# A change to a kernel

A Trainium2 kernel in raw Bass. Each change is traced through the code before it is run; then its result is given, and at the end why.

## The inputs

From the reference program:

~~~python
kernel_name = 'mk_prb_d4_jaxref_r8_6cdce6'
~~~

The reference program's inputs, by name, type and shape:

~~~text
L0_attn_x: float32 [2, 512, 256]
L0_attn_q_kernel: float32 [256, 256]
L0_attn_k_kernel: float32 [256, 64]
L0_attn_v_kernel: float32 [256, 64]
L0_attn_out_kernel: float32 [256, 256]
L0_ffn_router_w: float32 [256, 8]
L0_ffn_w1: float32 [8, 256, 512]
L0_ffn_v1: float32 [8, 256, 512]
L0_ffn_w2: float32 [8, 512, 256]
L1_attn_wq: float32 [256, 256]
L1_attn_bq: float32 [256]
L1_attn_wk: float32 [256, 256]
L1_attn_bk: float32 [256]
L1_attn_wv: float32 [256, 256]
L1_attn_bv: float32 [256]
L1_attn_wo: float32 [256, 256]
L1_attn_bo: float32 [256]
L1_ffn_SU_ug: float32 [256]
L1_ffn_SU_dp: float32 [1024]
L1_ffn_Wscale_ug: float32 [2048]
L1_ffn_Wscale_dp: float32 [256]
L1_ffn_W_up: float32 [1024, 256]
L1_ffn_W_gate: float32 [1024, 256]
L1_ffn_W_down: float32 [256, 1024]
L2_attn_Wq: float32 [256, 256]
L2_attn_bq: float32 [256]
L2_attn_Wk: float32 [256, 256]
L2_attn_bk: float32 [256]
L2_attn_Wv: float32 [256, 256]
L2_attn_bv: float32 [256]
L2_attn_Wo: float32 [256, 256]
L2_attn_bo: float32 [256]
L2_ffn_Wg: float32 [8, 256]
L2_ffn_W1: float32 [8, 128, 256]
L2_ffn_W2: float32 [8, 256, 128]
L2_ffn_W3: float32 [8, 128, 256]
L2_ffn_bias: float32 [8]
L3_attn_W_qkvz: float32 [256, 12288]
L3_attn_W_ba: float32 [256, 64]
L3_attn_conv_kernel: float32 [4, 1, 8192]
L3_attn_A_log: float32 [32]
L3_attn_dt_bias: float32 [32]
L3_attn_norm_weight: float32 [128]
L3_attn_W_out: float32 [4096, 256]
L3_ffn_lut: float32 [16]
L3_ffn_gate_idx: int32 [688, 256]
L3_ffn_up_idx: int32 [688, 256]
L3_ffn_down_idx: int32 [256, 688]
~~~

## The kernel

This version passes the check below. Parts that the changes do not touch are left out, as marked.

~~~python
from contextlib import ExitStack
import numpy as np
import concourse.bass as bass
from concourse import mybir
F32 = mybir.dt.float32
I32 = mybir.dt.int32
U32 = mybir.dt.uint32
ALU = mybir.AluOpType
ACT = mybir.ActivationFunctionType
AX = mybir.AxisListType
P = 128
B, T, C = 2, 512, 256
N = B * T
KC = C // P
TT = N // P
NH, HD = 16, 16
HP = 32
HG = P // HP
NG = NH // HG
BANK = 512
class Stage:
    stale = []
    def __init__(self, nc, name):
        self.nc, self.name, self.ctx, self.sem_ctx, self.sems = nc, name, ExitStack(), ExitStack(), []
# ... lines 25 to 39 left out
    def sem(self, name):
        self.sems.append(self.sem_ctx.enter_context(self.nc.semaphore(f"{self.name}_{name}")))
        return self.sems[-1]
def layer_norm(nc, name, ps, x, xn, mean_of, ident, ahead=None):
    with Stage(nc, name) as s:
# ... lines 45 to 51 left out
        ST = T // P
        with nc.Block() as block:
# ... lines 54 to 59 left out
            def _(pe):
# ... lines 61 to 72 left out
                for b in range(B):
                    pe.wait_ge(rstd_ready, b + 1)
                    for q in range(ST):
                        tt = b * ST + q
# ... lines 77 to 80 left out
            def _(dve):
# ... lines 82 to 92 left out
                for b in range(B):
                    dve.wait_ge(spread, b + 1)
                    dve.wait_ge(squared, KC * (b + 1))
                    for k in range(KC):
                        part = slice(b * T, (b + 1) * T)
                        dve.tensor_tensor(xn[:, k, part], xn[:, k, part], ps[:, 2 * B + b, :],
                                          ALU.mult).then_inc(normed, 1)
            @block.scalar
            def _(act):
                for b in range(B):
                    for k in range(KC):
                        act.wait_ge(centred, KC * b + k + 1)
                        part = slice(b * T, (b + 1) * T)
                        act.activation(square[:, k, part], xn[:, k, part],
# ... lines 107 to 113 left out
E_ALL = 8
TOP = 2
SLOT_TILES = 2 * N // P + E_ALL - 1
ROW = C + 4
class Look:
    def __init__(self, s, d, weights, first, entries, buf=None):
        self.weights, self.first, self.d = weights, first, d
        buf = buf or s.buf
        self.index_in = buf("index_in", [P, LOOKED], I32)
        self.table, self.entry = buf("table", [P, LUT]), buf("entry", [P, LUT])
        self.term = buf("term", [P, 2, LOOKED // 4])
        self.t_loaded, self.summed, self.term_ready = s.sem("t_loaded"), s.sem("summed"), s.sem("term_ready")
        self.units = 4 * entries
# ... lines 127 to 135 left out
    def unit(self, dve, n, done, e):
        q = n % 4
        part = slice(q * LOOKED // 4, (q + 1) * LOOKED // 4)
        dve.tensor_scalar(self.term[:, n % 2, :], self.index_in[:, part], self.entry[:, bass.ds(e, 1)],
                          self.table[:, bass.ds(e, 1)], ALU.is_equal, ALU.mult).then_inc(self.term_ready, 1)
        dve.wait_ge(self.term_ready, done + 1)
        dve.wait_ge(self.summed, done + 1)
# ... lines 143 to 153 stand in the diff
        self.strict, self.ones = s.buf("strict", [P, P]), s.buf("ones", [P, P])
        self.limit, self.segment = s.buf("limit", [P, E_ALL]), s.buf("segment", [P, E_ALL * TT])
        self.tile_no = s.buf("tile_no", [P, SLOT_TILES])
        self.choice, self.prob = s.buf("choice", [P, TT, E_ALL]), s.buf("prob", [P, TT, E_ALL])
        self.best, self.where = s.buf("best", [P, TT, 8]), s.buf("where", [P, TT, 8], U32)
        self.index, self.also = s.buf("index", [P, TT, 8]), s.buf("also", [P, TT, E_ALL])
        self.pick, self.part = s.buf("pick", [P, TOP, TT, E_ALL]), s.buf("part", [P, TOP, TT, E_ALL])
        self.taken = s.buf("taken", [P, TT, E_ALL])
        self.share, self.norm = s.buf("share", [P, TOP, TT]), s.buf("norm", [P, TT])
        self.count, self.upto = s.buf("count", [P, E_ALL, TT]), s.buf("upto", [P, E_ALL, TT])
        self.over, self.tiles = s.buf("over", [P, E_ALL, E_ALL]), s.buf("tiles", [P, E_ALL])
        self.ends, self.starts = s.buf("ends", [P, E_ALL]), s.buf("starts", [P, E_ALL])
        self.slot, self.slots_f = s.buf("slot", [P, TT, E_ALL]), s.buf("slots_f", [P, TOP, TT])
        self.slots = s.buf("slots", [P, TOP, TT], U32)
        self.past, self.of_tile = s.buf("past", [P, SLOT_TILES, E_ALL]), s.buf("of_tile", [P, SLOT_TILES])
        self.expert = s.buf("expert", [P, SLOT_TILES], I32)
        self.row = s.buf("row", [P, TOP, TT, ROW])
        (self.w_loaded, self.r_loaded, self.filled, self.logits_ready, self.r_step, self.prob_ready) = (
            s.sem("r_w_loaded"), s.sem("r_loaded"), s.sem("r_filled"), s.sem("logits_ready"), s.sem("r_step"),
            s.sem("prob_ready"))
        (self.ranks_ready, self.rows_psum, self.row_ready, self.scattered) = (
            s.sem("ranks_ready"), s.sem("rows_psum"), s.sem("row_ready"), whole.sem(name + "_scattered"))
        self.landed = whole.sem(name + "_landed")
# ... lines 177 to 181 left out
    def load_rest(self, sp):
        d = self.d
        sp.dma_start(self.order[:, :, :], d["order"]).then_inc(self.r_loaded, 16)
        sp.dma_start(self.strict[:, :], d["strict"]).then_inc(self.r_loaded, 16)
        sp.dma_start(self.ones[:, :], d["ones"]).then_inc(self.r_loaded, 16)
        sp.dma_start(self.limit[:, :], d["limit"]).then_inc(self.r_loaded, 16)
# ... lines 188 to 201 stand in the diff
        pe.wait_ge(self.w_loaded, 16)
        for tt in range(TT):
            for k in range(KC):
                mm = pe.matmul(ps[:, bank, tt * E_ALL:(tt + 1) * E_ALL], xn[:, k, tt * P:(tt + 1) * P],
                               self.wr[:, k, :], start=k == 0, stop=k == KC - 1)
        mm.then_inc(self.logits_ready, 1)
    def turn_rows(self, pe, ps, bank, xn, ident, p):
        if p >= 2:
            pe.wait_ge(self.row_ready, p - 1)
        for tt in (2 * p, 2 * p + 1):
            for k in range(KC):
                at = tt % 2 * C + k * P
                mm = pe.transpose(ps[:, bank, at:at + P], xn[:, k, tt * P:(tt + 1) * P], ident[:, :])
        mm.then_inc(self.rows_psum, 1)
    def ranks(self, pe, ps, bank):
        pe.wait_ge(self.r_step, 8)
        pe.matmul(ps[:, bank, 64:128], self.strict[:, :], self.taken[:, :, :].rearrange("p t e -> p (t e)"),
                  start=True, stop=True)
        pe.matmul(ps[:, bank, 128:192], self.ones[:, :], self.taken[:, :, :].rearrange("p t e -> p (t e)"),
                  start=True, stop=True).then_inc(self.ranks_ready, 1)
    def weigh(self, act, ps, bank):
        if self.by_sigmoid:
# ... lines 224 to 229 left out
    def take_rows(self, act, ps, bank, p):
        act.wait_ge(self.rows_psum, p + 1)
        of = ps[:, bank, :].rearrange("p (t c) -> p t c", c=C)
        act.activation(self.row[:, :, 2 * p:2 * p + 2, 0:C], of.unsqueeze(1).broadcast_to([P, TOP, 2, C]),
                       ACT.Copy).then_inc(self.row_ready, 1)
    def choose(self, dve, ps, bank):
        step = self.r_step
        dve.wait_ge(self.r_loaded, self.loaded())
        dve.wait_ge(self.logits_ready, 1)
        logits = ps[:, bank, 0:TT * E_ALL].rearrange("p (t e) -> p t e", e=E_ALL)
        if self.by_sigmoid:
            dve.wait_ge(self.prob_ready, 1)
            dve.tensor_tensor(self.choice[:, :, :], self.prob[:, :, :],
                              self.bias[:, :].unsqueeze(1).broadcast_to([P, TT, E_ALL]), ALU.add).then_inc(step, 1)
# ... lines 244 to 246 left out
        for tt in range(TT):
            last = dve.max(self.best[:, tt, :], self.choice[:, tt, :])
        last.then_inc(step, 1)
        dve.wait_ge(step, 2)
        for tt in range(TT):
            last = dve.max_index(self.where[:, tt, :], self.best[:, tt, :], self.choice[:, tt, :])
        last.then_inc(step, 1)
        dve.wait_ge(step, 3)
        dve.tensor_tensor(self.also[:, :, :], self.choice[:, :, :],
                          self.best[:, :, 0:1].broadcast_to([P, TT, E_ALL]), ALU.subtract).then_inc(step, 1)
        dve.tensor_copy(self.index[:, :, :], self.where[:, :, :]).then_inc(step, 1)
        dve.wait_ge(step, 5)
        for k in range(TOP):
            dve.tensor_tensor(self.pick[:, k, :, :], self.order[:, :, :],
                              self.index[:, :, k:k + 1].broadcast_to([P, TT, E_ALL]), ALU.is_equal).then_inc(step, 1)
# ... lines 262 to 264 left out
    def share_out(self, dve):
# ... lines 266 to 268 left out
        dve.tensor_tensor(self.part[:, :, :, :], self.pick[:, :, :, :],
                          self.prob[:, :, :].unsqueeze(1).broadcast_to([P, TOP, TT, E_ALL]),
# ... lines 271 to 274 left out
        dve.tensor_tensor(self.norm[:, :], self.share[:, 0, :], self.share[:, 1, :], ALU.add).then_inc(step, 1)
        dve.wait_ge(step, 11)
        dve.reciprocal(self.norm[:, :], self.norm[:, :]).then_inc(step, 1)
        dve.wait_ge(step, 12)
        dve.tensor_tensor(self.row[:, :, :, C], self.share[:, :, :],
                          self.norm[:, :].unsqueeze(1).broadcast_to([P, TOP, TT]), ALU.mult).then_inc(step, 1)
    def place(self, dve, ps, bank):
# ... lines 282 to 290 left out
        dve.tensor_tensor(self.over[:, :, :], self.upto[:, :, TT - 1:TT].broadcast_to([P, E_ALL, E_ALL]),
                          self.limit[:, :].unsqueeze(1).broadcast_to([P, E_ALL, E_ALL]), ALU.is_gt).then_inc(step, 1)
# ... lines 293 to 301 left out
        dve.scalar_tensor_tensor(self.count[:, :, :], self.starts[:, :].unsqueeze(2).broadcast_to([P, E_ALL, TT]),
# ... lines 303 to 307 left out
        dve.tensor_tensor(self.part[:, :, :, :], self.pick[:, :, :, :],
                          self.slot[:, :, :].unsqueeze(1).broadcast_to([P, TOP, TT, E_ALL]),
# ... lines 310 to 313 left out
        dve.tensor_copy(self.slots[:, :, :], self.slots_f[:, :, :]).then_inc(step, 1)
        dve.tensor_tensor(self.past[:, :, :], self.tile_no[:, :].unsqueeze(2).broadcast_to([P, SLOT_TILES, E_ALL]),
                          self.ends[:, :].unsqueeze(1).broadcast_to([P, SLOT_TILES, E_ALL]),
# ... lines 317 to 319 left out
        dve.wait_ge(step, 27)
        dve.tensor_scalar(self.expert[:, :], self.of_tile[:, :], float(E_ALL - 1), None, ALU.min).then_inc(step, 1)
# ... lines 322 to 329 stand in the diff
                                    self.row[:, k, tt, :], None).then_inc(self.scattered, 16)
LUT = 16
WIDE = 688
WF = -(-WIDE // P)
# ... lines 334 to 341 stand in the diff
        E_ROW = 2 * KC * FF + FT * C
        arena = -(-nc.sbuf_base // 64) * 64
# ... lines 344 to 359 left out
        xs = at("xs", [P, XS, ROW], 129.25)
# ... lines 361 to 363 left out
        look = Look(s, d, looked_up, 0, LUT // 2, lambda name, shape, dtype=F32: at(
            name, shape, {"index_in": 96, "term": 113, "table": 149.5, "entry": 149.625}[name], dtype))
        q_loaded, k_loaded, o_loaded, filled = (
            s.sem("q_loaded"), s.sem("k_loaded"), s.sem("o_loaded"), s.sem("filled"))
# ... lines 368 to 379 left out
        xs_loaded = [s.sem(f"xs_loaded{v}") for v in range(XS)]
# ... lines 381 to 383 left out
        gt_psum, gt_ready, y_psum, y_ready, landed = (
            s.sem("gt_psum"), s.sem("gt_ready"), s.sem("y_psum"), s.sem("y_ready"), route.landed)
        total_loaded, total_psum, sums_added = s.sem("total_loaded"), s.sem("total_psum"), s.sem("sums_added")
        NT = 2 * B * NG
        ST = T // P
# ... lines 389 to 391 left out
        V_BANK, ROUTE_BANK, SWAP_BANK, MIXED_BANK = 3, 7, 4, 6
# ... lines 393 to 397 left out
        TILES = SLOT_TILES
# ... lines 399 to 411 left out
        with nc.Block() as block:
            @block.sync
            def _(sp):
# ... lines 415 to 425 left out
                PARTS = ((0, "f0_w1", KC), (KC * FF, "f0_w3", KC), (2 * KC * FF, "f0_w2", FT))
                def load_part(e, j):
                    first, name, parts = PARTS[j]
                    sp.dma_start(w[:, e, first:first + KC * FF].rearrange("p (k n) -> p k n", n=KC * FF // parts),
                                 d[name][e, :, :].rearrange("(k p) n -> p k n", p=P)).then_inc(w_loaded[e], 16)
                def load_rows(i):
                    if i >= XS:
                        sp.wait_ge(landed, 16 * (i - XS + 1))
                    sp.dma_start(xs[:, i % XS, :], route.rows[i * P:(i + 1) * P, :]).then_inc(xs_loaded[i % XS], 16)
# ... lines 435 to 438 left out
                sp.wait_ge(route.scattered, 16 * TOP * TT)
# ... lines 440 to 450 left out
                sp.wait_ge(landed, 16 * TILES)
# ... lines 452 to 456 left out
            def _(pe):
# ... lines 458 to 494 left out
                def scores(gr):
# ... lines 496 to 502 left out
                    for j in range(HG):
                        rows = slice(j * HP, (j + 1) * HP)
                        pe.matmul(ps[:, score_bank[HG * gr + j], :], qk[rows, i, 1, st * P:(st + 1) * P],
                                  qk[rows, i, 0, :], start=True, stop=True).then_inc(score_ready, 1)
# ... lines 507 to 527 left out
                def turn_x(i):
                    pe.wait_ge(xs_loaded[i % XS], 16 * (i // XS + 1))
# ... lines 530 to 561 left out
                def down(i, e):
# ... lines 563 to 565 left out
                    else:
                        pe.wait_ge(y_ready, i - 1)
# ... lines 568 to 636 left out
                pe.wait_ge(gated_ready, TILES)
# ... lines 638 to 645 left out
            def _(act):
                def take_std(r):
                    act.wait_ge(rms_ready, r + 1)
                    if r == 0:
                        act.wait_ge(filled, 2)
# ... lines 651 to 689 left out
                def take_y(i):
# ... lines 691 to 693 left out
                    act.activation(y[:, i % 2, :], ps[:, Y + i % 2, 0:C], ACT.Copy,
                                   scale=xs[:, i % XS, C:C + 1]).then_inc(y_ready, 1)
# ... lines 696 to 706 left out
            def _(pool):
# ... lines 708 to 733 left out
                for tt in range(TT):
                    pool.wait_ge(probs_used, HG * (4 + 3 * tt))
                    route.scatter(pool, tt)
                for i in range(TILES):
                    pool.wait_ge(y_ready, i + 1)
# ... lines 739 to 744 left out
            def _(dve):
                dve.memset(eps[:, :], 1e-6).then_inc(filled, 1)
                dve.memset(values[:, :, :], 1.0).then_inc(filled, 1)
                look.clear(dve)
                route.choose(dve, ps, ROUTE_BANK)
                dve.wait_ge(filled, 2)
                dve.wait_ge(v_ready, 1)
                for b in range(B):
                    for g in range(NG):
                        first = (b * NG + g) * ST
# ... lines 755 to 819 left out
                for i in range(TILES):
# ... lines 821 to 823 left out
                    while units * (TILES - LOOK_FROM) < look.units * (i + 1 - LOOK_FROM):
                        look.unit(dve, units, units, units // 4)
                        units += 1
                for b in range(B):
                    for m in range(KC):
# ... lines 829 to 835 stand in the diff
        wv, wo = s.buf("wv", [P, KC, C]), s.buf("wo", [P, NG, C])
        bq, bk, bo = s.buf("bq", [P, NG]), s.buf("bk", [P, NG]), s.buf("bo", [P, KC])
# ... lines 838 to 840 left out
        sums_of, ident, floor = s.buf("sums_of", [P, P]), s.buf("ident", [P, P]), s.buf("floor", [P, P])
        above = s.buf("above", [P, P])
        qk_loaded, v_loaded, loaded = s.sem("qk_loaded"), s.sem("v_loaded"), s.sem("loaded")
        def load(sp):
# ... lines 845 to 848 left out
            for to, of in ((floor, "floor"), (ident, "ident"), (above, "above")):
# ... lines 850 to 855 left out
        norm(load)
# ... lines 857 to 874 left out
        ST = T // P
# ... lines 876 to 878 left out
        SETS, RING = 3, 6
        Q_BANK, K_BANK = 6, 7
        TOP_ROW = HD + 2
        def pair(n):
# ... lines 883 to 885 left out
        with nc.Block() as block:
# ... lines 887 to 892 left out
            def _(pe):
# ... lines 894 to 911 left out
                def project_v(t):
# ... lines 913 to 915 left out
                    for half in range(2):
                        tt = 2 * t + half
# ... lines 918 to 922 left out
                def row_scores(u):
# ... lines 924 to 929 left out
                    for n in (2 * u, 2 * u + 1):
                        for c in range(2):
                            j = n % 2 * 2 + c
                            rows = slice(j * HP, (j + 1) * HP)
# ... lines 934 to 946 left out
                def scores(u):
# ... lines 948 to 957 left out
                    for n in (2 * u, 2 * u + 1):
                        for c in range(2):
                            j = n % 2 * 2 + c
                            rows = slice(j * HP, (j + 1) * HP)
# ... lines 962 to 1104 left out
            def _(dve):
# ... lines 1106 to 1108 left out
                def row_top(n):
                    i, qt, half = pair(n)
# ... lines 1111 to 1115 left out
                    dve.tensor_tensor(own, own, above[:, :].unsqueeze(1).broadcast_to([P, 2, P]),
# ... lines 1117 to 1128 left out
                for n in range(ALL_UNITS):
                    i, kt, half = pair(n)
                    dve.wait_ge(score_psum, n + 1)
                    at = ps[:, banks(ALL_UNITS + n), 0:P]
                    dve.tensor_tensor(at, at, floor[:, :].unsqueeze(1).broadcast_to([P, 2, P]),
# ... lines 1134 to 1142 left out
                for b in range(B):
                    for m in range(KC):
                        dve.wait_ge(out_psum, b * KC + m + 1)
# ... lines 1146 to 1156 stand in the diff
        def load(sp):
            route.load_first(sp)
            sp.dma_start(w[:, :, :, :], d["a2_w"].rearrange("q (k p) n -> p q k n", p=P)).then_inc(loaded, 16)
            sp.dma_start(bias[:, :, :], d["a2_bias"]).then_inc(loaded, 16)
# ... lines 1161 to 1166 stand in the diff
        val = s.buf("val", [P, KC * B, T])
        total = s.buf("total", [P, KC * B, T])
        XS, DEEP = 6, 3
# ... lines 1170 to 1176 stand in the diff
            s.sem("phi_ready"), s.sem("val_ready"), s.sem("kv_ready"), s.sem("total_ready"),
            s.sem("ctx_ready"), s.sem("out_ready"), s.sem("added"))
        xs_loaded = [s.sem(f"xs_loaded{v}") for v in range(XS)]
# ... lines 1180 to 1187 stand in the diff
        RING, ROW_BANK, ROUTE_BANK = 5, 5, 7
        OUT_BANK = (0, 1, 5, 6)
        XT, H, GT, Y = (2, 3), (4, 7), (0, 1), (5, 6)
        TILES = SLOT_TILES
        def tile(t):
            return KINDS[t // (KC * B)], t // B % KC, t % B
        with nc.Block() as block:
            @block.sync
            def _(sp):
# ... lines 1197 to 1199 left out
                            "e p n -> p e n")).then_inc(e_loaded, 16)
                sp.dma_start(w_down[:, :, :], d["f2_w2"].rearrange("e p n -> p e n")).then_inc(e_loaded, 16)
# ... lines 1202 to 1224 stand in the diff
                    if t >= RING:
                        done = t - RING + 1
                        pe.wait_ge(relu_ready, min(done, 2 * KC * B))
                        if done > 2 * KC * B:
                            pe.wait_ge(val_ready, done - 2 * KC * B)
                    for k in range(KC):
# ... lines 1231 to 1238 stand in the diff
                    if b:
                        pe.wait_ge(route.row_ready, TT // 2)
# ... lines 1241 to 1245 left out
                def turn_x(i):
                    pe.wait_ge(xs_loaded[i % XS], 16 * (i // XS + 1))
                    if i >= 2:
                        pe.wait_ge(xt_ready, i - 1)
                    for k in range(KC):
                        mm = pe.transpose(ps[:, XT[i % 2], k * P:(k + 1) * P], xs[:, i % XS, k * P:(k + 1) * P],
                                          ident[:, :])
                    mm.then_inc(xt_psum, 1)
                def up(i, e):
# ... lines 1255 to 1259 left out
                    for k in range(KC):
                        mm = pe.matmul(ps[:, H[i % 2], 0:2 * FF], xt[:, i % DEEP, k, :], w_up[:, bass.ds(e, 1), k, :],
                                       start=k == 0, stop=k == KC - 1)
                    mm.then_inc(h_psum, 1)
                def turn_gated(i):
# ... lines 1265 to 1269 left out
                    pe.transpose(ps[:, GT[i % 2], 0:P], gated[:, i % DEEP, :], ident[:, :]).then_inc(gt_psum, 1)
                def down(i, e):
# ... lines 1272 to 1274 left out
                    else:
                        pe.wait_ge(y_ready, i - 1)
                    pe.matmul(ps[:, Y[i % 2], 0:C], gt[:, i % DEEP, :], w_down[:, bass.ds(e, 1), :],
# ... lines 1278 to 1290 left out
                for i in range(-1, TILES + 1):
                    if i + 1 < TILES:
                        expert[i + 1] = expert_of(i + 1)
                        up(i + 1, expert[i + 1])
                    if 2 <= i + 3 < TILES:
                        turn_x(i + 3)
                    if 0 <= i < TILES:
# ... lines 1298 to 1300 left out
                def turn_sums(b):
                    for m in range(KC):
                        for q in range(TT // B):
                            tt = b * TT // B + q
                            pe.wait_ge(both_added, tt // 2 + 1)
                            mm = pe.transpose(ps[:, XT[m] if b == 0 else H[m], q * P:(q + 1) * P],
                                              got[:, 0, tt, m * P:(m + 1) * P], ident[:, :])
                        mm.then_inc(sum_psum, 1)
                pe.wait_ge(xt_ready, TILES)
                turn_sums(0)
                pe.wait_ge(gated_ready, TILES)
                turn_sums(1)
            @block.scalar
            def _(act):
                route.weigh(act, ps, ROUTE_BANK)
# ... lines 1316 to 1338 left out
                    if i >= 2:
                        act.wait_ge(gated_ready, i - 1)
                    act.activation(act_h[:, i % 2, :], ps[:, H[i % 2], 0:FF], ACT.Silu).then_inc(silu_ready, 1)
# ... lines 1342 to 1348 stand in the diff
                take_x(1)
                for i in range(-1, TILES + 1):
                    if i + 1 < TILES:
                        silu(i + 1)
                    if 2 <= i + 3 < TILES:
                        take_x(i + 3)
                    if 0 <= i - 1:
                        take_y(i - 1)
            @block.gpsimd
# ... lines 1358 to 1369 stand in the diff
                route.choose(dve, ps, ROUTE_BANK)
                route.share_out(dve)
                route.place(dve, ps, ROUTE_BANK)
# ... lines 1373 to 1379 left out
                dve.wait_ge(filled, 1)
# ... lines 1381 to 1414 left out
                for i in range(TILES + 1):
                    if i < TILES:
                        gate(i)
# ... lines 1418 to 1424 stand in the diff
                    if pair % 2:
                        b = pair // 2
# ... lines 1427 to 1431 left out
class HadamardWeights:
    INTER = 1024
    def __init__(self, s, d):
        FT = self.INTER // P
        self.d = d
        self.gate, self.up = s.buf("w_gate", [P, KC, self.INTER]), s.buf("w_up", [P, KC, self.INTER])
        self.raw, self.mid = s.buf("w_raw", [P, FT, C]), s.buf("w_mid", [P, FT, C])
        self.had = s.buf("had", [P, P])
        self.su_ug, self.su_dp = s.buf("su_ug", [P, KC]), s.buf("su_dp", [P, FT])
        self.sc_up, self.sc_gate, self.sc_dp = (
            s.buf("sc_up", [P, FT]), s.buf("sc_gate", [P, FT]), s.buf("sc_dp", [P, KC]))
        self.small, self.w_loaded, self.down_loaded = s.sem("small"), s.sem("w_loaded"), s.sem("down_loaded")
        self.w_step = s.sem("w_step")
    def load(self, sp):
        d = self.d
        for to, of in ((self.su_ug, "f1_su_ug"), (self.had, "hadamard"), (self.su_dp, "f1_su_dp"),
                       (self.sc_up, "f1_sc_up"), (self.sc_gate, "f1_sc_gate"), (self.sc_dp, "f1_sc_dp")):
            sp.dma_start(to[:, :], d[of]).then_inc(self.small, 16)
        sp.dma_start(self.raw[:, :, :], d["f1_w_down"].rearrange("(f p) n -> p f n", p=P)).then_inc(self.down_loaded, 16)
        for to, of in ((self.gate, "f1_w_gate"), (self.up, "f1_w_up")):
# ... lines 1452 to 1454 left out
        for n, (of, to) in enumerate(((self.raw, self.mid), (self.mid, self.raw), (self.raw, self.mid))):
# ... lines 1456 to 1462 left out
def hadamard_layer(nc, s, ps, d, x, xn, looked_up, weights):
    INTER = 1024
    FT = INTER // P
# ... lines 1466 to 1470 left out
    signed, mixed = s.buf("signed", [P, KC, N]), s.buf("mixed", [P, KC, N])
    xh = s.buf("xh", [P, KC, N])
    act_h, gated = s.buf("act_h", [P, 2, T]), s.buf("gated", [P, 4, T])
    look = Look(s, d, looked_up, LUT // 2, LUT // 2)
# ... lines 1475 to 1479 left out
    TILES = FT * B
    with nc.Block() as block:
# ... lines 1482 to 1537 left out
        def _(dve):
# ... lines 1539 to 1557 left out
            for b in range(B):
                dve.wait_ge(down_done, TILES - B + b + 1)
# ... lines 1560 to 1563 left out
KH, VPK = 16, 2
VH = KH * VPK
TAPS = 4
CH = T // P
PR = B * VPK
def delta_and_looked_up(nc, ps, d, x, xn, norm, looked_up):
# ... lines 1570 to 1575 left out
    SB = 16
    NB = P // SB
# ... lines 1578 to 1581 left out
    t_dram = nc.dram_tensor("a3_t_dram", (2, P, 2, PR, SB), F32).ap()
    g_dram = nc.dram_tensor("a3_g_dram", (TT * VH, P), F32).ap()
    with Stage(nc, "a3") as s:
# ... lines 1585 to 1587 left out
        ident, upto, strict, floor = (s.buf(n, [P, P]) for n in ("ident", "upto", "strict", "floor"))
# ... lines 1589 to 1634 left out
        sums, var, rstd = s.buf("sums", [P, PR]), s.buf("var", [P, PR]), s.buf("rstd", [P, PR])
# ... lines 1636 to 1642 left out
        (filled,) = sems("filled")
# ... lines 1644 to 1686 left out
        def gate(kind, w, r):
            tt, vh = r // VPK * CH + w % CH, w // CH * VPK + r % VPK
# ... lines 1689 to 1708 left out
        with nc.Block() as block:
            @block.sync
            def _(sp):
                def load_gates(w):
# ... lines 1713 to 1716 left out
                    rows = g_dram.rearrange("(b c n) t -> c b n t", b=B, c=CH)[c, :, VPK * h:VPK * (h + 1), :]
                    sp.dma_start(gc_rows[:, w % 2, :, :].rearrange("p (b v) t -> p b v t", b=B),
                                 rows.partition_broadcast(P)).then_inc(gc_loaded[w % 2], 16)
# ... lines 1720 to 1737 left out
                def gather(w):
                    sp.wait_ge(sub_done, w + 1)
                    rows = t_dram[w % 2].rearrange("(b j) k r c -> b j k r c", b=NB)
# ... lines 1741 to 1784 left out
            def _(pe):
# ... lines 1786 to 1793 left out
                def project_z(g, n, to):
                    if n == 0:
                        pe.wait_ge(wz_loaded, 16 * g + 16)
                    for i in range(2):
                        tt = 2 * n + i
# ... lines 1799 to 1821 left out
                def make_scores(w):
                    before = parts_of(w - 3)
                    if before:
                        wait_part(pe, before[len(before) // 2 * 2 - 1])
# ... lines 1826 to 1978 left out
                def f_raise(t):
                    f, b, rows = f_tile(t)
# ... lines 1981 to 1997 left out
                def f_lower(t):
                    f, b, rows = f_tile(t)
# ... lines 2000 to 2098 left out
            def _(act):
# ... lines 2100 to 2157 left out
                def square(w):
# ... lines 2159 to 2161 left out
                    for r in range(PR):
                        act.activation(sq[:, r, :], xf[:, r, :], ACT.Square,
                                       accum_out=sums[:, r:r + 1]).then_inc(sq_ready, 1)
# ... lines 2165 to 2169 left out
                def f_silu(t):
                    f, b, rows = f_tile(t)
# ... lines 2172 to 2258 left out
            def _(pool):
                pool.memset(half[:, :], -0.5).then_inc(filled, 1)
                pool.wait_ge(filled, 1)
# ... lines 2262 to 2274 left out
                def substitute(w):
# ... lines 2276 to 2279 left out
                    rows = l16[:, w % 2, :].rearrange("p (j i) -> p j i", j=SB)
# ... lines 2281 to 2303 left out
            def _(dve):
                def convolve(g, i, j):
                    mt = order(g)[i]
                    tap = taps[:, g, mt * TAPS + j:mt * TAPS + j + 1]
                    rows, to = raw[:, mt, :, j:j + T], qkv[:, g % 2, mt, :, :]
                    if j == 0:
# ... lines 2310 to 2312 left out
                        dve.tensor_scalar(to, rows, tap, None, ALU.mult).then_inc(conv_step, 1)
# ... lines 2314 to 2396 left out
                def reduce(w):
# ... lines 2398 to 2400 left out
                    dve.tensor_scalar(var[:, :], sums[:, :], 1.0 / P, 1e-6, ALU.mult, ALU.add).then_inc(var_ready, 1)
# ... lines 2402 to 2407 left out
                def f_mul(t):
                    f, b, rows = f_tile(t)
# ... lines 2410 to 2413 left out
                    dve.tensor_tensor(f_gated[t % 4][0:rows, :], act_h[t % 2][0:rows, :],
                                      ps[0:rows, f_bank(t, 1), :], ALU.mult).then_inc(gated_ready, 1)
# ... lines 2416 to 2528 left out
def _heads_padded(w, copies=1):
    k = w.shape[0]
    out = np.zeros((k, w.shape[1] // HD * copies, HP), np.float32)
    out[:, :, :HD] = np.repeat(w.reshape(k, -1, HD), copies, axis=1)
    return np.ascontiguousarray(out.reshape(k, -1))
def _blocks(m):
    return m.reshape(-1, P, m.shape[1]).transpose(1, 0, 2).reshape(P, -1)
def _row_ends(tokens):
    ends = np.zeros(tokens.shape + (ROW - C - 1,), np.int32)
    ends[..., 0] = tokens
    return ends.view(np.float32)
def _constants():
    f = np.float32
    half = HD // 2
    frac = np.arange(0, HD, 2, dtype=f) / f(HD)
    inv = (f(1.0) / (f(10000.0) ** frac)).astype(f)
    ang = np.arange(T, dtype=f)[:, None] * inv[None, :]
    rope = np.zeros((P, 2, T), f)
    turn = np.zeros((P, P), f)
    sums_of = np.zeros((P, P), f)
# ... lines 2549 to 2563 left out
    slope, place = np.zeros((P, NG), f), np.zeros((P, T), f)
    for p in range(HD, P, HP):
        slope[p] = f(HD ** 0.5) * slopes[p // HP::HG]
        place[p] = np.arange(T) - T // 2
        place[p + 2] = -1.0
    return {
# ... lines 2570 to 2573 left out
        "ident": np.eye(P, dtype=f), "hadamard": had,
        "entry": np.tile(np.arange(LUT, dtype=f), (P, 1)),
        "slope": slope, "place": place,
        "ident32": np.tile(np.eye(HP, dtype=f), (P // HP, 1)),
        "ident16": np.tile(np.eye(HP // 2, dtype=f).reshape(1, -1), (HP, 1)),
        "side": np.repeat(np.tile(np.repeat(np.eye(2, dtype=f), HP // 2, axis=0), (P // HP, 1))[:, :, None],
                          HP // 2, axis=2),
        "above": np.where(np.tril(np.ones((P, P), bool)), f(0), f(-1e30)).astype(f),
        "order": np.tile(np.arange(E_ALL, dtype=f), (P, TT, 1)),
# ... lines 2583 to 2590 stand in the diff
    a["x_t"] = i["L0_attn_x"].reshape(N, C).T
    a["a0_wq"] = _heads_padded(i["L0_attn_q_kernel"])
    a["a0_wk"] = _heads_padded(i["L0_attn_k_kernel"], HG)
    a["a0_wv"] = i["L0_attn_v_kernel"]
    a["a0_wo"] = _heads_padded(i["L0_attn_out_kernel"].T).T
    def columns(v):
        return v.reshape(-1, P).T
# ... lines 2598 to 2604 left out
    a["a2_w"] = np.stack([i["L2_attn_W" + c].T for c in "qkv"])
    a["a2_bias"] = np.stack([columns(i["L2_attn_b" + c]) for c in "qkv"], axis=1)
# ... lines 2607 to 2617 left out
    down = np.zeros((WF * P, C), np.int32)
    down[:WIDE] = i["L3_ffn_down_idx"].T
    a["f3_index"] = np.concatenate(
        [_blocks(i["L3_ffn_gate_idx"].T), _blocks(i["L3_ffn_up_idx"].T), _blocks(down)], axis=1)
    a["f3_lut"] = i["L3_ffn_lut"]
    a["a3_w"] = i["L3_attn_W_qkvz"].reshape(C, KH, 6 * P).transpose(1, 0, 2)
    a["a3_wo"] = i["L3_attn_W_out"].reshape(KH, VPK * P, C)
    a["a3_w_ba"] = i["L3_attn_W_ba"].reshape(C, KH, 2, VPK).transpose(0, 2, 1, 3).reshape(C, 2 * VH)
    taps = i["L3_attn_conv_kernel"].reshape(TAPS, -1)
    q_taps, k_taps = (t.reshape(TAPS, KH, 1, P) for t in (taps[:, :KH * P], taps[:, KH * P:2 * KH * P]))
    by_head = np.concatenate([q_taps, k_taps, taps[:, 2 * KH * P:].reshape(TAPS, KH, VPK, P)], axis=2)
    a["a3_taps"] = by_head.transpose(3, 1, 2, 0).reshape(P, KH, 4 * TAPS)
# ... lines 2630 to 2633 left out
def build(nc, d, stages=ALL):
    with Stage(nc, "all") as s:
        x, xn, mean_of = s.buf("x", [P, KC, N]), s.buf("xn", [P, KC, N]), s.buf("mean_of", [P, P])
        ident = s.buf("ident", [P, P])
        looked_up = s.buf("looked_up", [P, LOOKED])
        ps = s.ctx.enter_context(nc.psum_tensor("ps", [P, 8, BANK], F32))
        arrived = s.sem("arrived")
        with nc.Block() as block:
            @block.sync
            def _(sp):
                sp.dma_start(x[:, :, :], d["x_t"].rearrange("(k p) t -> p k t", p=P)).then_inc(arrived, 16)
                sp.dma_start(mean_of[:, :], d["mean_of"]).then_inc(arrived, 16)
                sp.dma_start(ident[:, :], d["ident"]).then_inc(arrived, 16)
                sp.wait_ge(arrived, 48)
# ... lines 2648 to 2654 stand in the diff
            with Stage(nc, "f1") as h:
                weights = HadamardWeights(h, d)
# ... lines 2657 to 2663 stand in the diff
    import concourse.bacc as bacc
    from concourse.bass_utils import run_bass_kernel_spmd
    nc = bacc.Bacc("TRN2", target_bir_lowering=False, num_devices=1)
    arrays = _arrays({k: np.asarray(v) for k, v in inputs.items()})
    d = {k: nc.dram_tensor(f"in_{k}", v.shape, mybir.dt.from_np(v.dtype), kind="ExternalInput").ap()
         for k, v in arrays.items()}
    d["out_t"] = nc.dram_tensor("out_t", (C, N), F32, kind="ExternalOutput").ap()
    build(nc, d)
    r = run_bass_kernel_spmd(nc, [{f"in_{k}": v for k, v in arrays.items()}], core_ids=[0])
    return np.ascontiguousarray(r.results[0]["out_t"].T).reshape(B, T, C)
~~~

## The check

Each version is built for the chip and then run in the instruction-level simulator with its race detector on. The run must end, and the outputs must be finite and agree with the reference within bounds. A version can fail by a data race, a semaphore race, a deadlock, NaN or inf, wrong values, a read of memory that it has not written, or a refusal by the build. The simulator fills memory that was never written with NaN and refuses most reads of bytes that still belong to an earlier tile.

## Change 1, to the kernel above

~~~diff
--- before.py
+++ after.py
@@ -143,11 +143,11 @@
         dve.tensor_tensor(self.weights[:, part], self.weights[:, part], self.term[:, n % 2, :],
                           ALU.add).then_inc(self.summed, 1)
 class Routing:
-    def __init__(self, nc, s, whole, d, name, by_sigmoid, rows=None):
-        self.name, self.d, self.by_sigmoid = name, d, by_sigmoid
-        self.taken_over = rows is not None
-        self.rows = rows if self.taken_over else nc.dram_tensor(name + "_rows", (SLOT_TILES * P, ROW), F32).ap()
-        self.sums = None if self.taken_over else nc.dram_tensor(name + "_sums", (N + P, C), F32).ap()
+    def __init__(self, nc, s, whole, d, name, by_sigmoid, apart):
+        self.name, self.d, self.by_sigmoid, self.apart = name, d, by_sigmoid, apart
+        self.places = TOP * N if apart else N
+        self.rows = nc.dram_tensor(name + "_rows", (SLOT_TILES * P, ROW), F32).ap()
+        self.sums = nc.dram_tensor(name + "_sums", (self.places + P, C), F32).ap()
         self.wr = s.buf("wr", [P, KC, E_ALL])
         self.bias = s.buf("expert_bias", [P, E_ALL])
         self.order = s.buf("order", [P, TT, E_ALL])
@@ -188,14 +188,16 @@
         sp.dma_start(self.segment[:, :], d["segment"]).then_inc(self.r_loaded, 16)
         sp.dma_start(self.tile_no[:, :], d["tile_no"]).then_inc(self.r_loaded, 16)
         for k in range(TOP):
-            sp.dma_start(self.row[:, k, :, C + 1:], d["token"]).then_inc(self.r_loaded, 16)
+            sp.dma_start(self.row[:, k, :, C + 1:], d["token"][k if self.apart else 0]).then_inc(self.r_loaded, 16)
         if self.by_sigmoid:
             sp.dma_start(self.bias[:, :], d[self.name + "_bias"].partition_broadcast(P)).then_inc(self.r_loaded, 16)
     def fill(self, sp):
+        blank = self.d["blank"][1 if self.apart else 0]
         sp.dma_start(self.rows.rearrange("(i p) w -> p i w", p=P),
-                     self.d["blank"].unsqueeze(1).broadcast_to([P, SLOT_TILES, ROW])).then_inc(self.filled, 16)
-        sp.dma_start(self.sums.rearrange("(i p) w -> p i w", p=P),
-                     self.d["blank"][:, 0:C].unsqueeze(1).broadcast_to([P, N // P + 1, C])).then_inc(self.filled, 16)
+                     blank.unsqueeze(1).broadcast_to([P, SLOT_TILES, ROW])).then_inc(self.filled, 16)
+        if not self.apart:
+            sp.dma_start(self.sums.rearrange("(i p) w -> p i w", p=P),
+                         blank[:, 0:C].unsqueeze(1).broadcast_to([P, N // P + 1, C])).then_inc(self.filled, 16)
     def loaded(self):
         return 16 * (self.RESTS + self.by_sigmoid)
     def logits(self, pe, ps, bank, xn):
@@ -322,8 +324,7 @@
     def scatter(self, pool, tt):
         if tt == 0:
             pool.wait_ge(self.row_ready, TT // 2)
-            if not self.taken_over:
-                pool.wait_ge(self.filled, 2 * 16)
+            pool.wait_ge(self.filled, 16 if self.apart else 2 * 16)
             pool.wait_ge(self.r_step, self.SLOTS)
         for k in range(TOP):
             pool.indirect_dma_start(self.rows, bass.IndirectOffsetOnAxis(self.slots[:, k, tt:tt + 1], 0),
@@ -334,8 +335,7 @@
 LOOKED = 2 * KC * WIDE + WF * C
 def rope_and_experts(nc, whole, ps, d, x, xn, ident, looked_up):
     with Stage(nc, "a0") as s:
-        route = Routing(nc, s, whole, d, "f0", False)
-        rows = route.rows
+        route = Routing(nc, s, whole, d, "f0", False, False)
         FF = 512
         FT = FF // P
         XS = 4
@@ -829,7 +829,6 @@
                         dve.wait_ge(total_psum, b * KC + m + 1)
                         to = x[:, m, b * T:(b + 1) * T]
                         dve.tensor_tensor(to, to, ps[:, b * KC + m, :], ALU.add).then_inc(sums_added, 1)
-    return rows
 def alibi_attention(nc, ps, d, x, xn, norm, then):
     with Stage(nc, "a1") as s:
         wq, wk = s.buf("wq", [P, KC, NG * P]), s.buf("wk", [P, KC, NG * P])
@@ -1146,11 +1145,11 @@
                         part = x[:, m, b * T:(b + 1) * T]
                         dve.scalar_tensor_tensor(part, ps[:, b * KC + m, :], bo[:, m:m + 1], part,
                                                  ALU.add, ALU.add).then_inc(added, 1)
-def linear_and_experts(nc, whole, ps, d, x, xn, ident, norm, rows):
+def linear_and_experts(nc, whole, ps, d, x, xn, ident, norm):
     with Stage(nc, "a2") as s:
         w = s.buf("w", [P, 3, KC, C])
         wo, bias, bo = s.buf("wo", [P, KC, C]), s.buf("bias", [P, 3, KC]), s.buf("bo", [P, KC])
-        route = Routing(nc, s, whole, d, "f2", True, rows)
+        route = Routing(nc, s, whole, d, "f2", True, True)
         FF = 128
         w_up, w_down = s.buf("w_up", [P, E_ALL, KC, 2 * FF]), s.buf("w_down", [P, E_ALL, C])
         loaded, e_loaded = s.sem("loaded"), s.sem("e_loaded")
@@ -1161,6 +1160,7 @@
             route.load_rest(sp)
             sp.dma_start(wo[:, :, :], d["a2_wo"].rearrange("(k p) n -> p k n", p=P)).then_inc(loaded, 16)
             sp.dma_start(bo[:, :], d["a2_bo"]).then_inc(loaded, 16)
+            route.fill(sp)
         norm(load)
         ones = s.buf("scan_ones", [P, T])
         expo, relu = s.buf("expo", [P, 2 * KC * B, T]), s.buf("relu", [P, 2 * KC * B, T])
@@ -1170,7 +1170,6 @@
         xs, xt = s.buf("xs", [P, XS, ROW]), s.buf("xt", [P, DEEP, KC, P])
         act_h, gated, gt = s.buf("act_h", [P, 2, FF]), s.buf("gated", [P, DEEP, FF]), s.buf("gt", [P, DEEP, P])
         y, got = s.buf("y", [P, 4, C]), s.buf("got", [P, TOP, TT, C])
-        y_dram = nc.dram_tensor("f2_y", (SLOT_TILES * P, C), F32).ap()
         filled, proj_ready, exp_ready, relu_ready = (
             s.sem("filled"), s.sem("proj_ready"), s.sem("exp_ready"), s.sem("relu_ready"))
         phi_ready, val_ready, kv_ready, total_ready, ctx_ready, out_ready, added = (
@@ -1180,8 +1179,8 @@
         xt_psum, xt_ready, h_psum, silu_ready, gated_ready, gt_psum, gt_ready, y_psum, y_ready = (
             s.sem("xt_psum"), s.sem("xt_ready"), s.sem("h_psum"), s.sem("silu_ready"), s.sem("gated_ready"),
             s.sem("gt_psum"), s.sem("gt_ready"), s.sem("y_psum"), s.sem("y_ready"))
-        y_stored = [s.sem(f"y_stored{v}") for v in range(4)]
-        got_loaded = [whole.sem(f"f2_got_loaded{pair}") for pair in range(TT // 2)]
+        y_put = [whole.sem(f"f2_y_put{v}") for v in range(4)]
+        got_loaded = [s.sem(f"got_loaded{pair}") for pair in range(TT // 2)]
         both_added, sum_psum, sums_added = s.sem("both_added"), s.sem("sum_psum"), s.sem("sums_added")
         KINDS = (1, 2, 0)
         NT = 3 * KC * B
@@ -1202,23 +1201,25 @@
                 Stage.clear_stale(sp)
                 def load_rows(i):
                     if i >= XS:
-                        sp.wait_ge(y_ready, i - XS + 1)
+                        before = i - XS
+                        sp.wait_ge(y_put[before % 4], 16 * (before // 4 + 1))
                     sp.dma_start(xs[:, i % XS, :], route.rows[i * P:(i + 1) * P, :]).then_inc(xs_loaded[i % XS], 16)
-                def store(i):
-                    sp.wait_ge(y_ready, i + 1)
-                    sp.dma_start(y_dram[i * P:(i + 1) * P, :], y[:, i % 4, :]).then_inc(y_stored[i % 4], 16)
                 sp.wait_ge(route.scattered, 16 * TOP * TT)
-                for i in range(XS):
+                for i in range(TILES):
                     load_rows(i)
-                for i in range(TILES):
-                    store(i)
-                    if i + XS < TILES:
-                        load_rows(i + XS)
+                for v in range(4):
+                    sp.wait_ge(y_put[v], 16 * ((TILES - 1 - v) // 4 + 1))
+                for pair in range(TT // 2):
+                    for k in range(TOP):
+                        first = k * N + 2 * pair * P
+                        sp.dma_start(got[:, k, 2 * pair:2 * pair + 2, :], route.sums[first:first + 2 * P, :].rearrange(
+                            "(t p) c -> p t c", p=P)).then_inc(got_loaded[pair], 16)
             @block.tensor
             def _(pe):
                 route.logits(pe, ps, ROUTE_BANK, xn)
                 for p in range(TT // 2):
                     route.turn_rows(pe, ps, ROW_BANK + p % 2, xn, ident, p)
+                route.ranks(pe, ps, ROUTE_BANK)
                 pe.wait_ge(loaded, 4 * 16)
                 for t in range(NT):
                     kind, m, b = tile(t)
@@ -1231,8 +1232,6 @@
                         mm = pe.matmul(ps[:, t % RING, :], w[:, kind, k, m * P:(m + 1) * P],
                                        xn[:, k, b * T:(b + 1) * T], start=k == 0, stop=k == KC - 1)
                     mm.then_inc(proj_ready, 1)
-                    if t == 3:
-                        route.ranks(pe, ps, ROUTE_BANK)
                 def put_out(b, m):
                     pe.wait_ge(val_ready, KC * B)
                     pe.wait_ge(relu_ready, 2 * KC * B)
@@ -1342,7 +1341,7 @@
                 def take_y(i):
                     act.wait_ge(y_psum, i + 1)
                     if i >= 4:
-                        act.wait_ge(y_stored[i % 4], 16 * (i // 4))
+                        act.wait_ge(y_put[i % 4], 16 * (i // 4))
                     act.activation(y[:, i % 4, :], ps[:, Y[i % 2], 0:C], ACT.Copy,
                                    scale=xs[:, i % XS, C:C + 1]).then_inc(y_ready, 1)
                 take_x(0)
@@ -1358,12 +1357,11 @@
             def _(pool):
                 for tt in range(TT):
                     route.scatter(pool, tt)
-                for v in range(4):
-                    pool.wait_ge(y_stored[v], 16 * ((TILES - 1 - v) // 4 + 1))
-                for tt in range(TT):
-                    for k in range(TOP):
-                        pool.indirect_dma_start(got[:, k, tt, :], None, y_dram, bass.IndirectOffsetOnAxis(
-                            route.slots[:, k, tt:tt + 1], 0)).then_inc(got_loaded[tt // 2], 16)
+                for i in range(TILES):
+                    pool.wait_ge(y_ready, i + 1)
+                    pool.indirect_dma_start(
+                        route.sums, bass.IndirectOffsetOnAxis(xs[:, i % XS, C + 1:C + 2].bitcast(U32), 0),
+                        y[:, i % 4, :], None).then_inc(y_put[i % 4], 16)
             @block.vector
             def _(dve):
                 dve.memset(ones[:, :], 1.0).then_inc(filled, 1)
@@ -1418,7 +1416,7 @@
                     if i >= 1:
                         take_gated(i - 1)
                 for pair in range(TT // 2):
-                    dve.wait_ge(got_loaded[pair], 16 * TOP * 2)
+                    dve.wait_ge(got_loaded[pair], 16 * TOP)
                     of = slice(2 * pair, 2 * pair + 2)
                     dve.tensor_tensor(got[:, 0, of, :], got[:, 0, of, :], got[:, 1, of, :],
                                       ALU.add).then_inc(both_added, 1)
@@ -2583,8 +2581,9 @@
         "limit": np.tile(np.where(np.arange(E_ALL) > 0, P * np.arange(E_ALL), -1).astype(f), (P, 1)),
         "segment": np.tile((np.arange(E_ALL * TT) % TT > 0).astype(f), (P, 1)),
         "tile_no": np.tile(np.arange(SLOT_TILES, dtype=f), (P, 1)),
-        "token": _row_ends(np.arange(N).reshape(TT, P).T),
-        "blank": np.concatenate([np.zeros((P, C + 1), f), _row_ends(N + np.arange(P))], axis=1),
+        "token": np.stack([_row_ends(k * N + np.arange(N).reshape(TT, P).T) for k in range(TOP)]),
+        "blank": np.stack([np.concatenate([np.zeros((P, C + 1), f), _row_ends(k * N + np.arange(P))], axis=1)
+                           for k in (1, TOP)]),
     }
 def _arrays(i):
     a = _constants()
@@ -2648,7 +2647,7 @@
         if "n0" in stages:
             layer_norm(nc, "n0", ps, x, xn, mean_of, ident)
         if "a0" in stages:
-            rows = rope_and_experts(nc, s, ps, d, x, xn, ident, looked_up)
+            rope_and_experts(nc, s, ps, d, x, xn, ident, looked_up)
         def norm(name):
             return lambda ahead: layer_norm(nc, name, ps, x, xn, mean_of, ident, ahead)
         if "a1" in stages:
@@ -2657,7 +2656,7 @@
                 alibi_attention(nc, ps, d, x, xn, norm("n1"), weights)
                 hadamard_layer(nc, h, ps, d, x, xn, looked_up, weights)
         if "a2" in stages:
-            linear_and_experts(nc, s, ps, d, x, xn, ident, norm("n2"), rows)
+            linear_and_experts(nc, s, ps, d, x, xn, ident, norm("n2"))
         if "a3" in stages:
             delta_and_looked_up(nc, ps, d, x, xn, norm("n3"), looked_up)
 def kernel(**inputs):
~~~

### Trace

1. Inventory, in diff order.
 - `Routing.__init__`: a flag `apart` replaces `rows=None`. Each route now owns DRAM `rows` (23*128 x 260) and `sums` (`places + P` rows: 1024+128 for f0, 2048+128 for f2).
 - `load_rest`: the token source is `d["token"][k if self.apart else 0]`.
 - `fill`: `blank` is indexed; the `sums` fill happens only when not apart.
 - `scatter`: waits `filled` for 16 (apart) or 32.
 - a0: constructor arguments change and `rows` is no longer returned.
 - a2: `load` gains `route.fill(sp)`; `y_dram` goes; `y_stored` becomes `y_put` (held by `whole`); `got_loaded` moves to stage `s`.
 - a2 SP: `load_rows` waits `y_put`, `store` goes, and final loads of `got` come from `route.sums`.
 - a2 PE: `ranks` moves from after t == 3 to before the projections.
 - a2 ACT: `take_y` waits `y_put`. Pool: indirect gathers become indirect scatters into `sums`. DVE: `got_loaded` wait is 16*TOP.
 - Constants: `token` and `blank` gain a leading axis. `build`: calls follow.

2. Shapes of the constants. `np.arange(N).reshape(TT, P).T` is [128, 8]; `_row_ends` adds 3 columns (ROW - C - 1 = 3), so `token` is [2, 128, 8, 3]. `self.row[:, k, :, C + 1:]` is [128, 8, 3], which matches `token[k]`. Each `blank` entry is [128, 257 + 3] = [128, 260]. Entry 0 holds N + p and entry 1 holds 2N + p. f0 takes token 0 and blank 0, the same bits as before. The shapes agree.

3. Is `filled` met? In f0, `fill` makes two DMAs, giving 32, and the wait is 32. In f2, `route.fill(sp)` makes one, giving 16, and `scatter` waits 16 at tt == 0. The increment is issued in `load`, beside the `r_loaded` DMAs of the same stage. Both waits ask for the full total, so no partial completion count can satisfy them.

4. Does moving `ranks` make a cycle? It waits `r_step` 8. DVE begins `memset(ones)`, then, in the printed kernel, `choose`; its steps are 1 (choice), 2, 3, 4, 5, 6 and 7 (picks), with the eighth in left-out lines. `choose` needs `logits_ready` (PE, already issued), `r_loaded` and `prob_ready` (ACT's first call, `weigh`). None of the printed waits needs a projection. `turn_rows` for p = 2, 3 needs `row_ready` 1 and 2, and already stood ahead of the projections. Bank 7 is outside RING banks 0-4 and row banks 5, 6. ACT's read of bank 7 in `weigh` ends before `prob_ready`, hence before step 8, so the PE write to columns 64-191 cannot meet it. No deadlock and no bank conflict.

5. `load_rows` by hand, XS = 6. i = 0..5 wait only for scattered >= 256. i = 6: before = 0, `y_put[0]` >= 16. i = 13: before = 7, `y_put[3]` >= 32, tile 7 being the second on that semaphore. i = 22: before = 16, `y_put[0]` >= 80, the fifth. The put of tile i-6 read the index column of that xs slot, and it follows `take_y`, which follows PE's reading. Overwriting the slot is therefore ordered.

6. Can this starve? PE at iteration i turns tile i+3, whose load needs the put of i-3. That needs `take_y(i-3)`, done by ACT at iteration i-2, and the matching `down`, whose printed position in the PE loop is left out; the old code needed `y_ready` of the same tile. Pool has only `y_ready` to wait for after its 16 scatters. `take_y(4)` needs `y_put[0]` >= 16, tile 0; `take_y(22)` needs `y_put[2]` >= 80, tile 18, the fifth on that semaphore. No wait points forward.

7. Is there more than one DMA in flight on one `y_put`? Tile i+4 is put after `y_ready` i+5, after `take_y(i+4)` waited for tile i. One at a time per semaphore, so no mixed fill. Final waits: v = 0, 1, 2 give 96 and v = 3 gives 19//4 + 1 = 5, or 80. That is 6+6+6+5 = 23 puts, equal to TILES.

8. Values and coverage. Entry (token, k) carries place k*N + token, so the 2048 entries cover rows 0..2047 once. Unused slots hold place 2048 + p. SP reads first = k*1024 + 256*pair, 256 rows as "(t p) c -> p t c", which puts token (2*pair + t)*128 + p at [p, k, 2*pair + t]. The last read is 1024 + 768 .. 2047. The unfilled pad rows 2048..2175 are never read. No unwritten byte is reached and the index stays within 2176 rows. y is scaled by column C, weight 0 for pads on zero xs, so finite.

9. `got_loaded[pair]`: two DMAs of 16, wait 32. Full total, sound. DVE then adds k = 0 and k = 1, giving the same sum as before.

10. Operands of the new scatter: source `y[:, i % 4, :]` [128, 256] in SBUF, destination DRAM, offsets `xs[:, i % XS, C + 1:C + 2].bitcast(U32)` [128, 1]. Both element widths are 4 bytes. ACT read the same xs row before `y_ready`, so its load is ordered ahead. The form matches the remaining `route.scatter` call.

11. Do two puts write the same DRAM row? Within one tile, pads go to 2048 + p, distinct per partition, which satisfies the Trainium skill's DMA rule that indices be unique in one DMA. Across tiles they repeat: two tiles with a pad in partition 127 both name row 2175. Adjacent puts are not ordered by a wait; tile i and i+4 are (step 7). The DMA page says one queue does not order completions. So unordered write pairs exist in the pad rows whenever two padded tiles are adjacent, likely at the expert ends and in the trailing blank tiles. Both write zeros, and nothing reads those rows.

12. Would this be reported? The kept `route.scatter` issues 16 unordered indirect writes to `rows`, with distinct actual slots. That excludes a detector that takes the entire destination of each scatter, but leaves open one following actual rows. The printed lines do not settle it; the result is unharmed either way.

13. Weighing. Semaphores, places, waits, shapes and the moved `ranks` close. The only exposed access is the repeated pad rows of `sums`, possible as a data race and harmless to values. The riskiest read, `got` from unfilled `sums`, is closed by `sp.wait_ge(y_put[v], 16 * ((TILES - 1 - v) // 4 + 1))` and the full coverage of 2048 places. The forecast leans to a pass, with a data race on the pad rows as the main alternative.

Verdict before the run: it passes the check (chance of passing: 60 in 100).

### Result

The version failed with a data race.

~~~text
RaceCondition: Single-core race (core 0)
WRITE(f2_sums) without proper synchronization with prior op WRITE(f2_sums) that updates all_f2_y_put2 to 16, but this WRITE only waited on all_f2_y_put2 >= 0 since its last clear or decrement (48 increments before that are not counted). Both are SDMA packets (numbered per (queue, engine) ring, over the whole run, in the order their producers registered them): prior is packet #57 on SWDGE queue 0 (qPoolDynamic) engine 6; current is packet #58 on SWDGE queue 0 (qPoolDynamic) engine 6: same ring (engine 6), but no packet from #57 up to (not including) #58 carries DMB or WB, and a bit on the later [cut]
Prior Instruction I-7963 :  PL DMACopy out=[dt.float32@f2_sums_set:[[256, 2176], [1, 256]]] in=[dt.float32@a2_y_set+512:[[1024, 128], [1, 256]], dt.uint32@a2_xs_set+777:[[1560, 128], [1, 1]], R[Pool_last_index_7961]] queue=qPoolDynamic mode=Copy oob_is_err=True cce_op=AluOpType.bypass single_packet=False ant_dge_precooked=False  update:S[all_f2_y_put2]+=16
Current Instruction I-7967 :  PL DMACopy out=[dt.float32@f2_sums_set:[[256, 2176], [1, 256]]] in=[dt.float32@a2_y_set+768:[[1024, 128], [1, 256]], dt.uint32@a2_xs_set+1037:[[1560, 128], [1, 1]], R[Pool_last_index_7965]] queue=qPoolDynamic mode=Copy oob_is_err=True cce_op=AluOpType.bypass single_packet=False ant_dge_precooked=False  update:S[all_f2_y_put3]+=16
~~~

## Trying a fix

Step 11 found this. Source offsets 512 (prior) and 768 (current) select tiles 2 and 3, signalling `all_f2_y_put2` and `all_f2_y_put3`; the message is cut after its ring note. Pool must wait for each put before issuing the next, covering every repeated pad place.

~~~diff
--- before.py
+++ after.py
@@ -1360,4 +1360,6 @@
                 for i in range(TILES):
                     pool.wait_ge(y_ready, i + 1)
+                    if i >= 1:
+                        pool.wait_ge(y_put[(i - 1) % 4], 16 * ((i - 1) // 4 + 1))
                     pool.indirect_dma_start(
                         route.sums, bass.IndirectOffsetOnAxis(xs[:, i % XS, C + 1:C + 2].bitcast(U32), 0),
~~~

Put i now follows the full completion of put i - 1, so all 23 writes to `f2_sums` form one chain, whichever rows the detector takes. Put 3 waits for `y_put[2]` at 16, and put 22 for `y_put[1]` at 96, its sixth. Each wait names a put already issued, so no cycle arises, and no total changes. The remaining risk is a later fault hidden behind this race, such as one in the `got` loads, which appear covered by the final waits. Chance of passing: 89 in 100.

The patched version passed the check.

The pass confirms that ordering each put behind its predecessor removes the reported race; it tells nothing of a chip, where the patched version was not run. The added wait cures the fault but orders more than needed: tiles that share no pad place wait too. The change's scatter into `sums` stays, while the overlap of successive puts is given up. Separate pad places for each tile, through `blank` and the height of `sums`, would be another place to mend.

## Why change 1 failed

The DMA page of the Trainium skill gives the rule that decides the case: one ring or queue does not order two writes; the completion semaphore does. Before the change, `store` wrote disjoint rows of `y_dram`, so no two stores needed an order.

By the code a chip would not be harmed: both pad writes carry zeros and the `got` loads stop at row 2047. Chip not run.

The trace in hindsight. Step 11 found the kind of pair that the message reports, and step 13 kept it as the main alternative, yet leaned to a pass. Harmless values could not save the version, because the check lists a data race as a failure in its own right. Step 12 had already seen that a checker following actual rows remained possible, then left the matter unsettled.

"Likely" in step 11 could also have been backed by a count. There are 23*128 - 2048 = 896 pad slots. For one partition, pads spaced at least four tiles apart number at most six (tiles 0, 4, ..., 20), so 128 partitions allow only 768 at that spacing. 896 exceeds that, so some two puts within three tiles name the same row for any routing. This count was available from `SLOT_TILES`, `blank` and the `take_y` wait. It makes two puts within three tiles on one row certain; an unordered pair among them, and with a checker that follows actual rows the race too, stays likely, not certain, since the `y_put` wait in `load_rows` also orders some of those puts.

Steps 7 and 8 hold when recounted: 23 puts as 6+6+6+5, and 2048 places covered once. The wait chain of step 6 also left room for the patched version's extra wait, since each put waits only for one issued before it.

To carry over. When a scatter's filler entries share dump rows, count whether two DMAs with no completion wait between them can name one row. Such a pair is a race under this check even if the rows are never read and the values are equal.
